# Re-spacing of the side-job table, the second norm and router slots, and the SP queue's q/k copies

A Trainium2 kernel in raw Bass, reviewed for correctness before it was run.

## The reference

~~~python
import numpy as np
import jax
import jax.numpy as jnp
def _softmax(x, axis=-1):
    return jax.nn.softmax(x, axis=axis)
def _gelu(x):
    return jax.nn.gelu(x, approximate=True)
def _silu(x):
    return jax.nn.silu(x)
def _sigmoid(x):
    return jax.nn.sigmoid(x)
def _layernorm(x, axis=-1, eps=1e-05):
    m = jnp.mean(x, axis=axis, keepdims=True)
    v = jnp.var(x, axis=axis, keepdims=True)
    return (x - m) / jnp.sqrt(v + eps)
def _scatter_add(tgt, idx, src, axis=0):
    return tgt.at[idx].add(src)
def _segment_sum(src, seg, n):
    return jax.ops.segment_sum(src, seg, n)
kernel_name = 'mk_flamingo_gated_d1_seqx_r4_7cdfb2'
def setup_inputs(seed: int=0):
    np.random.seed(seed)
    _w = jnp.asarray
    def _rec_inputs():
        import jax
        import jax.numpy as jnp
        _rk = jax.random.key(seed)
        x = -0.0002928 + 1 * jax.random.normal(jax.random.fold_in(_rk, 1), (8, 512, 256), jnp.float32)
        _lenS = 512 - jax.random.randint(jax.random.fold_in(_rk, 7), (8,), 0, max(1, 512 // 4) + 1, jnp.int32)
        _lenS2 = 512 - jax.random.randint(jax.random.fold_in(_rk, 8), (8,), 0, max(1, 512 // 4) + 1, jnp.int32)
        _ctx_512P = jax.random.normal(jax.random.fold_in(_rk, 11), (8, 16, 128), jnp.float32)
        _ctx_512c = jax.random.dirichlet(jax.random.fold_in(_rk, 511), 0.3 * jnp.ones((16,), jnp.float32), (8, 512))
        _ctx_512t = jnp.einsum('bsk,bkd->bsd', _ctx_512c, _ctx_512P)
        _ctx_512t = _ctx_512t * jax.lax.rsqrt(jnp.mean(jnp.square(_ctx_512t)) + 1e-12) * 0.953939
        ctx_512 = -1.52775e-05 + 0.999936 * (_ctx_512t + 0.3 * jax.random.normal(jax.random.fold_in(_rk, 611), (8, 512, 128), jnp.float32))
        _g = jax.random.normal(jax.random.fold_in(_rk, 9001), (2, 1), jnp.float32)
        _g = jnp.sign(_g) * jnp.maximum(jnp.abs(_g), 1.0) + (_g == 0) * 1.0
        g_xattn = _g[0]
        g_ffn = _g[1]
        return (x, ctx_512, g_xattn, g_ffn)
    x, ctx_512, g_xattn, g_ffn = _rec_inputs()
    def _L0_xattn_setup():
        import jax, jax.numpy as jnp
        import numpy as np
        NUM_HEADS = 16
        HEAD_DIM = 64
        Q_DIM = 256
        KV_DIM = 128
        INNER = NUM_HEADS * HEAD_DIM
        key = jax.random.key(seed)
        ks = jax.random.split(key, 7)
        B, N, M = (32, 128, 512)
        q = jax.random.normal(ks[0], (B, N, Q_DIM), dtype=jnp.float32)
        kv = jax.random.normal(ks[1], (B, M, KV_DIM), dtype=jnp.float32)
        Wq = jax.random.normal(ks[2], (Q_DIM, INNER), dtype=jnp.float32) / np.sqrt(Q_DIM)
        Wk = jax.random.normal(ks[3], (KV_DIM, INNER), dtype=jnp.float32) / np.sqrt(KV_DIM)
        Wv = jax.random.normal(ks[4], (KV_DIM, INNER), dtype=jnp.float32) / np.sqrt(KV_DIM)
        Wo = jax.random.normal(ks[5], (INNER, Q_DIM), dtype=jnp.float32) / np.sqrt(INNER)
        bo = jax.random.normal(ks[6], (Q_DIM,), dtype=jnp.float32) * 0.01
        return {'q': q, 'kv': kv, 'Wq': Wq, 'Wk': Wk, 'Wv': Wv, 'Wo': Wo, 'bo': bo}
    _L0_xattn_all = _L0_xattn_setup()
    _L0_xattn_in = {k: v for k, v in _L0_xattn_all.items() if k in ('Wq', 'Wk', 'Wv', 'Wo', 'bo')}
    del _L0_xattn_all
    def _L0_ffn_setup():
        import jax, jax.numpy as jnp
        import numpy as np
        TOP_K = 2
        N_EXPERTS = 8
        key = jax.random.key(seed)
        k1, k2, k3, k4 = jax.random.split(key, 4)
        B, C, L, O, E = (8, 1024, 256, 256, N_EXPERTS)
        scale = 1.0 / np.sqrt(L)
        return {'x': jax.random.normal(k1, (B, C, L), dtype=jnp.float32), 'gate_w': jax.random.normal(k2, (E, L), dtype=jnp.float32) * scale, 'expert_w': jax.random.normal(k3, (E, O, L), dtype=jnp.float32) * scale, 'expert_b': jax.random.normal(k4, (E, O), dtype=jnp.float32) * scale}
    _L0_ffn_all = _L0_ffn_setup()
    _L0_ffn_in = {k: v for k, v in _L0_ffn_all.items() if k in ('gate_w', 'expert_w', 'expert_b')}
    del _L0_ffn_all
    return {'x': x, 'ctx_512': ctx_512, 'g_xattn': g_xattn, 'g_ffn': g_ffn, 'L0_xattn_Wq': _L0_xattn_in['Wq'], 'L0_xattn_Wk': _L0_xattn_in['Wk'], 'L0_xattn_Wv': _L0_xattn_in['Wv'], 'L0_xattn_Wo': _L0_xattn_in['Wo'], 'L0_xattn_bo': _L0_xattn_in['bo'], 'L0_ffn_gate_w': _L0_ffn_in['gate_w'], 'L0_ffn_expert_w': _L0_ffn_in['expert_w'], 'L0_ffn_expert_b': _L0_ffn_in['expert_b']}
def reference(x, ctx_512, g_xattn, g_ffn, L0_xattn_Wq, L0_xattn_Wk, L0_xattn_Wv, L0_xattn_Wo, L0_xattn_bo, L0_ffn_gate_w, L0_ffn_expert_w, L0_ffn_expert_b):
    import jax
    import jax.numpy as jnp
    def _L0_xattn_ref(q, kv, Wq, Wk, Wv, Wo, bo):
        import jax, jax.numpy as jnp
        import numpy as np
        NUM_HEADS = 16
        HEAD_DIM = 64
        Q_DIM = 256
        KV_DIM = 128
        INNER = NUM_HEADS * HEAD_DIM
        B, N, _ = q.shape
        M = kv.shape[1]
        scale = HEAD_DIM ** (-0.5)
        qh = (q @ Wq).reshape(B, N, NUM_HEADS, HEAD_DIM).transpose(0, 2, 1, 3)
        kh = (kv @ Wk).reshape(B, M, NUM_HEADS, HEAD_DIM).transpose(0, 2, 1, 3)
        vh = (kv @ Wv).reshape(B, M, NUM_HEADS, HEAD_DIM).transpose(0, 2, 1, 3)
        scores = jnp.einsum('bhnd,bhmd->bhnm', qh, kh) * scale
        attn = jax.nn.softmax(scores, axis=-1)
        out = jnp.einsum('bhnm,bhmd->bhnd', attn, vh)
        out = out.transpose(0, 2, 1, 3).reshape(B, N, INNER)
        return out @ Wo + bo
    def _L0_ffn_ref(x, gate_w, expert_w, expert_b):
        import jax, jax.numpy as jnp
        import numpy as np
        TOP_K = 2
        N_EXPERTS = 8
        B, C, L = x.shape
        E, O, _ = expert_w.shape
        xt = x.reshape(-1, L)
        router_logits = jnp.einsum('tl,el->te', xt, gate_w)
        probs = jax.nn.softmax(router_logits.astype(jnp.float32), axis=-1)
        routing_weights, selected = jax.lax.top_k(probs, TOP_K)
        comb = jnp.sum(jax.nn.one_hot(selected, E, dtype=routing_weights.dtype) * routing_weights[..., None], axis=1)
        comb = comb.astype(x.dtype)
        out = jnp.zeros((xt.shape[0], O), dtype=x.dtype)
        for e in range(E):
            ye = xt @ expert_w[e].T + expert_b[e]
            out = out + ye * comb[:, e:e + 1]
        return out.reshape(B, C, O)
    x = x + jnp.tanh(g_xattn[0]) * _L0_xattn_ref(_layernorm(x, axis=-1), ctx_512, L0_xattn_Wq, L0_xattn_Wk, L0_xattn_Wv, L0_xattn_Wo, L0_xattn_bo)
    x = x + jnp.tanh(g_ffn[0]) * _L0_ffn_ref(_layernorm(x, axis=-1), L0_ffn_gate_w, L0_ffn_expert_w, L0_ffn_expert_b)
    return x
_drawn_inputs = setup_inputs
def setup_inputs(seed=0):
    import zlib
    import numpy as np
    out = dict(_drawn_inputs(seed))
    spreads = {}
    factors = {}
    for name, (base, spread) in spreads.items():
        noise = np.random.default_rng([zlib.crc32(name.encode()), seed]).standard_normal(out[name].shape)
        drawn = base * np.exp(spread * noise) if base else spread * noise
        out[name] = jnp.asarray(drawn.astype(out[name].dtype))
    for name, factor in factors.items():
        out[name] = (out[name] * factor).astype(out[name].dtype)
    return out
~~~

## The kernel before

This version passed the check below.

Parts that the change does not touch are left out, as marked.

~~~python
import math
from contextlib import ExitStack
import concourse.bass as bass
from concourse import mybir
F32 = mybir.dt.float32
F32R = mybir.dt.float32r
F16 = mybir.dt.float16
ALU = mybir.AluOpType
ACT = mybir.ActivationFunctionType
AX = mybir.AxisListType
P = 128
BATCHES, TOKENS, DIM = 8, 512, 256
CTX, HEADS, HEAD = 128, 16, 64
INNER = HEADS * HEAD
EXPERTS = 8
TT = TOKENS // P
LC = DIM // P
PAIRS = HEADS // 2
HALVES = INNER // 512
EC = EXPERTS * DIM // 512
GROUP = 2
EPS = 1e-5
SCALE = HEAD ** -0.5
P_SHIFT = 7 * math.log(2.0)
V_RANGE = 30000.0
ROUNDS = PAIRS // GROUP
MT = TT // 2
HH = HEADS // HALVES
PRO, FIRST, LOOP, LAST, EPI = "pro", "first", "loop", "last", "epi"
PLACED = {
    (0, 0): [("v", 0, 0)], (0, 1): [("v", 1, 0), ("v", 2, 0)], (0, 2): [("q", 2)], (0, 3): [("k", 2)],
    (1, 0): [("v", 3, 0)], (1, 2): [("ot", 7)],
    (2, 0): [("wo", 3, 0)], (2, 1): [("wo", 3, 1)], (2, 2): [("q", 3)], (2, 3): [("k", 3)],
    (3, 1): [("v", 0, 1)], (3, 2): [("ot", 0)], (3, 3): [("v", 1, 1)],
    (4, 1): [("x2t", 0), ("x2t", 1)], (4, 2): [("q", 4), ("k", 4)], (4, 3): [("router",)],
    (5, 1): [("logits",)], (5, 2): [("ot", 1)], (5, 3): [("v", 2, 1)],
    (6, 1): [("q", 5), ("k", 5)], (6, 2): [("wo", 0, 0)], (6, 3): [("wo", 0, 1)],
    (7, 1): [("expert", 0, 0)], (7, 2): [("ot", 2)], (7, 3): [("expert", 0, 1), ("gates",)],
    (8, 0): [("v", 3, 1)], (8, 1): [("q", 6)], (8, 2): [("bias", 1), ("expert", 0, 2)], (8, 3): [("k", 6)],
    (9, 0): [("bias", 0)], (9, 1): [("expert", 0, 3), ("bound",)], (9, 2): [("ot", 3)], (9, 3): [("expert", 1, 0)],
    (10, 0): [("expert", 1, 1)], (10, 1): [("q", 7)], (10, 2): [("wo", 1, 0)], (10, 3): [("k", 7)],
    (11, 0): [("expert", 1, 2), ("xt", 0)], (11, 1): [("wo", 1, 1)], (11, 2): [("ot", 4)],
    (11, 3): [("xt", 1), ("expert", 1, 3)],
    (12, 0): [("expert", 2, 0)], (12, 1): [("q", 0)], (12, 2): [("expert", 2, 1)], (12, 3): [("k", 0)],
    (13, 0): [("expert", 2, 2)], (13, 1): [("expert", 2, 3)], (13, 2): [("ot", 5)], (13, 3): [("expert", 3, 0)],
    (14, 0): [("expert", 3, 1)], (14, 1): [("q", 1)], (14, 2): [("wo", 2, 0)], (14, 3): [("k", 1)],
    (15, 0): [("expert", 3, 2)], (15, 1): [("wo", 2, 1)], (15, 2): [("ot", 6)], (15, 3): [("expert", 3, 3)],
}
VALUES_SLOT = 0
VALUES_BACK = 2
NORMALISE_SLOT = 1
PE_ORDER = (
    ('scores maximum values jobs',
     'maximum scores jobs values',
     'scores maximum values jobs',
     'maximum scores jobs values'),
    ('scores maximum values jobs',
     'maximum scores jobs values',
     'scores values maximum jobs',
     'maximum scores jobs values'))
ACT_ORDER = (
    ('hi exp copy',
     'copy hi exp',
     'hi exp copy',
     'hi exp copy'),
    ('hi copy exp',
     'copy hi exp',
     'hi exp copy',
     'exp hi copy'))
DVE_ORDER = (
    ('normalise whole maximum lo',
     'normalise whole maximum lo',
     'normalise whole maximum lo',
     'lo normalise maximum whole'),
    ('normalise whole maximum lo',
     'normalise whole maximum lo',
     'normalise whole lo maximum',
     'lo normalise maximum whole'))
LN2_AT, LN2_APPLY_AT = (3, 0), (3, 2)
LN2_POWER_AT = (3, 0)
LOGITS_AT = (5, 3)
ROUTE_SLOTS = [(5, 3), (6, 0), (6, 1), (6, 2), (6, 3), (7, 0)]
BOUND_AT = (9, 0)
LN1_AT, LN1_APPLY_AT = (8, 1), (10, 0)
LN1_POWER_AFTER = 8
KV_HI_AT, KV_LO_AT = (11, 1), (11, 2)
LOOPED = 3
SLOTS = 3
def jobs_of(kind, h, t):
    jobs = PLACED.get((h, t), [])
    absent = {FIRST: [("ot", PAIRS - 1)] + [("wo", ROUNDS - 1, j) for j in range(MT)] + EXPERT_JOBS,
              LOOP: [], LAST: NEXT_JOBS}[kind]
    return [name for name in jobs if name not in absent]
NEXT_JOBS = [("xt", 0), ("xt", 1), ("q", 0), ("k", 0), ("q", 1), ("k", 1), ("bound",)]
SUMMED = [name for _at in sorted(PLACED) for name in PLACED[_at] if name[0] in ("bias", "expert")]
EXPERT_JOBS = [name for _at in sorted(PLACED) for name in PLACED[_at]
               if name[0] in ("x2t", "router", "logits", "gates", "bias", "expert")]
BEFORE_GATES = [name for name in EXPERT_JOBS if name[0] == "expert"][TT - 1]
LAST_JOBS = [name for name in EXPERT_JOBS if name[0] not in ("gates", "bias")]
LAST_JOBS[LAST_JOBS.index(BEFORE_GATES) + 1:LAST_JOBS.index(BEFORE_GATES) + 1] = [("gates",)]
LAST_JOBS[-3:-3] = [("bias", 0), ("bias", 1)]
assert LAST_JOBS[-1] == SUMMED[-1]
JOBS = {PRO: NEXT_JOBS, EPI: [("ot", PAIRS - 1)] + [("wo", ROUNDS - 1, j) for j in range(MT)] + LAST_JOBS}
for _kind in (FIRST, LOOP, LAST):
    JOBS[_kind] = [name for _h in range(HEADS) for _t in range(TT) for name in jobs_of(_kind, _h, _t)]
SPLIT = ("q", "k", "v", "xt", "ot", "x2t")
HI = {kind: [n for n in names if n[0] in SPLIT] for kind, names in JOBS.items()}
BANKS = 3
EXTRA_BANKS = 4
assert len(JOBS[LOOP]) % BANKS == 0
def maximum_at(kind, h, t):
    g, u = (h + 1, t + TT // 2) if t < TT // 2 else (h + 2, t - TT // 2)
    return (g, u) if g < HEADS or kind != LAST else None
def taken_in(kind, h, t):
    names = jobs_of(kind, *((h, t - 1) if t else (h - 1, TT - 1))) if (h, t) != (0, 0) else []
    return names + (jobs_of(kind, h, t) if (h, t) == (HEADS - 1, TT - 1) else [])
class Iteration:
    def __init__(self, kind, b, turn):
        self.kind, self.b, self.turn = kind, b, turn
    def head_slot(self, h):
        return 2 * ((PAIRS * self.turn + h // 2) % SLOTS) + h % 2
    def pair_slot(self, name):
        ahead = PAIRS if self.kind != PRO and name in NEXT_JOBS else 0
        return self.head_slot(2 * (name[1] + ahead))
    def copied(self, p):
        return 4 * self.b + p // 2
    def start(self, lists):
        n = {kind: len(names) for kind, names in lists.items()}
        return {PRO: 0, FIRST: n[PRO], LOOP: (self.b - 1) * n[LOOP] + (n[PRO] + n[FIRST]),
                LAST: n[PRO] + n[FIRST] + (BATCHES - 2) * n[LOOP],
                EPI: n[PRO] + n[FIRST] + (BATCHES - 2) * n[LOOP] + n[LAST]}[self.kind]
    def done(self, lists, name):
        return self.start(lists) + (lists[self.kind].index(name) + 1)
    def done_before(self, lists, name):
# ... lines 135 to 156 left out
def build(nc, x, kv_t, g_xattn, g_ffn, wq, wk, wv, wo, bo, gate_t, expert_t, expert_b, out):
# ... lines 158 to 161 left out
    with ctx:
        def sb(name, shape, dt=F32):
            return ctx.enter_context(nc.sbuf_tensor(name, shape, dt))
        def bank(name):
            return ctx.enter_context(nc.psum_tensor(name, [P, 512], F32))
        def sem(name):
            return ctx.enter_context(nc.semaphore(name))
# ... lines 169 to 191 left out
        QA = sb("QA", [P, 2 * SLOTS, TOKENS], F32R)
        QB = sb("QB", [P, 4, TOKENS], F32R)
        KA = sb("KA", [P, 2 * SLOTS, TOKENS], F32R)
        KB = sb("KB", [P, 4, TOKENS], F32R)
# ... lines 196 to 225 left out
        MX = [bank("MX0"), bank("MX1")]
        ST = [bank("ST0"), bank("ST1")]
        MB = [bank(f"MB{n}") for n in range(BANKS)]
        PV = bank("PV")
        SHARED = MB + MX + ST
# ... lines 231 to 264 left out
        block = ctx.enter_context(nc.Block())
        def tile_count(b, h, t):
            return b * (HEADS * TT) + (h * TT + t + 1)
        def st_bank(h, t):
# ... lines 269 to 281 left out
        def early_pair(it, p):
            return it.kind == FIRST and p < 2
        late = [(wo[256 * k:256 * (k + 1), :].rearrange("(c p) n -> p c n", p=P),
                 wo_s[:, 0, 2 * k:2 * k + 2, :], wo_s[:, 1, 2 * k:2 * k + 2, :]) for k in range(PAIRS // 2)]
        late += [(expert_t[P * c:P * (c + 1), 512 * k:512 * (k + 1)],
                  ex_s[:, 0, c, 512 * k:512 * (k + 1)], ex_s[:, 1, c, 512 * k:512 * (k + 1)])
                 for c in range(LC) for k in range(EC)]
        def late_raw(n):
            raw = late_stage[:, 512 * (n % 2):512 * (n % 2 + 1)]
            return raw.rearrange("p (c n) -> p c n", c=2) if n < PAIRS // 2 else raw
        CONST_POOL = EXPERTS + 5
        CONST_DVE = 3
        def run(engine, step=None, slot=None, before=None, after=None):
            def turn(it):
                if before:
                    before(it)
                for h in range(HEADS):
                    if step:
                        step(it, h)
                    for t in range(TT if slot else 0):
                        slot(it, h, t)
                if after:
                    after(it)
            turn(Iteration(FIRST, 0, 0))
            with engine.Fori(0, (BATCHES - 2) // LOOPED) as n:
                for k in range(LOOPED):
                    turn(Iteration(LOOP, n * LOOPED + (k + 1), (k + 1) % LOOPED))
            turn(Iteration(LAST, BATCHES - 1, (BATCHES - 1) % LOOPED))
        @block.sync
        def _(sp):
            sp.dma_start(xin[:, :, :], x_v[:, 0:TT, :]).then_inc(x_in, 16)
            sp.dma_start(kvin[:, :], kv_v[:, 0, :]).then_inc(kv_in, 16)
            sp.dma_start(stage_q[:, :, early], wq_v[:, :, early]).then_inc(wq_in, 16)
            sp.dma_start(stage_k, wk).then_inc(wk_in, 16)
            sp.dma_start(stage_q[:, :, rest], wq_v[:, :, rest]).then_inc(wq_rest_in, 16)
            sp.dma_start(stage_v, wv).then_inc(wv_in, 16)
            sp.dma_start(gates[:, 0:1], g_xattn.partition_broadcast(P)).then_inc(small_in, 16)
            sp.dma_start(gates[:, 1:2], g_ffn.partition_broadcast(P)).then_inc(small_in, 16)
            sp.dma_start(bo_t[:, :], bo.partition_broadcast(P)).then_inc(small_in, 16)
            sp.dma_start(eb[:, :], expert_b).then_inc(small_in, 16)
            sp.dma_start(gt_f[:, :, :], gate_t.rearrange("(c p) e -> p c e", p=P)).then_inc(small_in, 16)
            def copy_early(it, name):
                kind, p = name
                heads = slice(2 * p, 2 * p + 2)
                dst, src, copied = ((QA[HEAD:P, heads, :], QA[0:HEAD, heads, :], qa_in) if kind == "q" else
                                    (KB[0:HEAD, heads, :], KA[0:HEAD, heads, :], kb_in))
                sp.wait_ge(job_hi, it.done(HI, name))
                sp.dma_start(dst.bitcast(F32), src.bitcast(F32)).then_inc(copied[p % 2], 16)
            def copy_first(it, name):
                kind, p = name
                s = it.pair_slot(name)
                sp.wait_ge(job_hi, it.done(HI, name))
                for i in range(2):
                    rows = slice(HEAD * i, HEAD * (i + 1))
                    if kind == "q":
                        sp.dma_start(QA[0:HEAD, s + i, :].bitcast(F32), q_hl[rows, 0, :].bitcast(F32))\
                          .then_inc(qa_in[p % 2], 16)
                        sp.dma_start(QA[HEAD:P, s + i, :].bitcast(F32), q_hl[rows, 0, :].bitcast(F32))\
                          .then_inc(qa_in[p % 2], 16)
                    else:
                        sp.dma_start(KA[0:HEAD, s + i, :].bitcast(F32), k_hl[rows, 0, :].bitcast(F32))\
                          .then_inc(ka_in[p % 2], 16)
                if kind == "k":
                    sp.wait_ge(job_free, it.done(JOBS, name) + BANKS)
                    for i in range(2):
                        rows = slice(HEAD * i, HEAD * (i + 1))
                        sp.dma_start(KA[HEAD:P, s + i, :].bitcast(F32), k_hl[rows, 1, :].bitcast(F32))\
                          .then_inc(ka_in[p % 2], 16)
            def copy_second(it, h):
                p = h // 2 + 1
                sp.wait_ge(st_ready, tile_count(it.b, h - 1, TT - 1))
                for i in range(2):
                    rows = slice(HEAD * i, HEAD * (i + 1))
                    sp.dma_start(KB[0:HEAD, 2 * (p % 2) + i, :].bitcast(F32), k_hl[rows, 0, :].bitcast(F32))\
                      .then_inc(kb_in[p % 2], 16)
                    sp.dma_start(QB[0:HEAD, 2 * (p % 2) + i, :].bitcast(F32), q_hl[rows, 1, :].bitcast(F32))\
                      .then_inc(qb_in[p % 2], 16)
            def row(it, h, t):
                sp.wait_ge(max_free, tile_count(it.b, h, t) + 2)
                sp.dma_start(QB[HEAD:HEAD + 1, h % 4, t * P:(t + 1) * P].bitcast(F32),
                             nmax[:, h % 2, t:t + 1].bitcast(F32), allow_slow_non_contiguous=True)\
                  .then_inc(row_in[h % 2], 16)
            pro = Iteration(PRO, 0, 0)
            for name in [name for name in JOBS[PRO] if name[0] in "qk"]:
                if name == ("q", 1):
                    for t in range(TT):
                        row(pro, 0, t)
                copy_early(pro, name)
            for t in range(TT // 2):
                row(pro, 1, t)
            def before(it):
                if it.kind != LAST:
                    sp.wait_ge(kmax_step, it.b + 1)
                    sp.wait_ge(kv_hi, it.b + 1)
                    sp.wait_ge(kv_lo, it.b + 1)
                    sp.dma_start(kvin[:, :], kv_v[:, bass.ds(it.b + 1, 1), :].rearrange("c a k -> c (a k)"))\
                      .then_inc(kv_in, 16)
            def step(it, h):
                if it.kind == FIRST and h < len(late):
                    if h >= 2:
                        sp.wait_ge(late_lo, h - 1)
                    sp.dma_start(late_raw(h), late[h][0]).then_inc(late_in[h % 2], 16)
                for t in range(TT):
                    if h % 2 == 0 and t == 0 and not (it.kind == FIRST and h == 0) and \
                            not (it.kind == LAST and h == HEADS - 2):
                        copy_second(it, h)
                    if maximum_at(it.kind, h, t):
                        row(it, *maximum_at(it.kind, h, t))
                    for kind, later in (("q", 1), ("k", 2)):
                        n = h * TT + t - later
                        for name in taken_in(it.kind, n // TT, n % TT) if n >= 0 else []:
                            if name[0] == kind:
                                copy_first(it, name)
                if h == 5 and it.kind != LAST:
                    sp.wait_ge(ln1_done, it.b + 1)
                    sp.wait_ge(x_bias, it.b + 1)
                    sp.dma_start(xin[:, :, :], x_v[:, bass.ds(it.b * TT + TT, TT), :]).then_inc(x_in, 16)
            def after(it):
                if it.kind != FIRST:
                    store(it)
            def store(it):
                m = it.b - 1
                sp.wait_ge(job_free, it.done(JOBS, SUMMED[-1]) + BANKS)
                sp.dma_start(out_v[:, bass.ds(m * TT, TT), :], acc[:, :, :]).then_inc(y_out, 16)
            run(sp, step, before=before, after=after)
            store(Iteration(EPI, BATCHES, BATCHES % LOOPED))
            sp.wait_ge(y_out, 16 * BATCHES + 16)
        @block.gpsimd
        def _(pool):
            pool.memset(ident[:, :], 0.0).then_inc(const_pool, 1)
            for e in range(EXPERTS):
                pool.memset(order[:, e:e + 1], float(EXPERTS - e)).then_inc(const_pool, 1)
            pool.memset(minus_half[:, :], -0.5).then_inc(const_pool, 1)
            pool.memset(v_s[:, 0, :, :, HEAD:HEAD + 1], 1.0).then_inc(const_pool, 1)
            pool.memset(v_s[:, 1, :, :, HEAD:HEAD + 1], 0.0).then_inc(const_pool, 1)
            pool.wait_ge(const_pool, EXPERTS + 4)
            pool.affine_select(out=ident[:, :], in_=ident[:, :], compare_op=ALU.not_equal, fill=1.0, base=0,
                               pattern=[[-1, P]], channel_multiplier=1).then_inc(const_pool, 1)
            def power(n, var, rstd_done, shift_done):
                pool.wait_ge(var, n)
                pool.tensor_tensor(rstd[:, :], ve[:, :], minus_half[:, :], ALU.pow).then_inc(rstd_done, 1)
                pool.wait_ge(rstd_done, n)
                pool.tensor_tensor(shift[:, :], less[:, :], rstd[:, :], ALU.mult).then_inc(shift_done, 1)
            power(1, ln1_var, ln1_rstd, ln1_shift)
            pool.wait_ge(w_hi, 2)
            pool.tensor_tensor(wk_s[:, 1, :], stage_k, wk_s[:, 0, :].bitcast(F32), ALU.subtract).then_inc(w_lo, 1)
            pool.wait_ge(w_hi, 3)
            pool.tensor_tensor(wv_s[:, 1, :], stage_v, wv_s[:, 0, :].bitcast(F32), ALU.subtract).then_inc(w_lo, 1)
            pool.wait_ge(w_hi, 5)
            pool.tensor_tensor(gt_s[:, 1, :, :], gt_f[:, :, :], gt_s[:, 0, :, :].bitcast(F32), ALU.subtract)\
                .then_inc(w_lo, 1)
            def step(it, h):
                for t in range(TT):
                    pool.wait_ge(p_hi, tile_count(it.b, h, t))
                    pool.tensor_tensor(p_s[:, h % 2, 1, t, :], pf[:, t, :], p_s[:, h % 2, 0, t, :], ALU.subtract)\
                        .then_inc(p_lo, 1)
                    if (h, t) == LN2_POWER_AT and it.kind != FIRST:
                        power(it.b, ln2_var, ln2_rstd, ln2_shift)
                    if (h, t) == KV_LO_AT and it.kind != LAST:
                        pool.wait_ge(kv_hi, it.b + 2)
                        pool.tensor_tensor(kv_s[:, 1, :], kvin[:, :], kv_s[:, 0, :].bitcast(F32), ALU.subtract)\
                            .then_inc(kv_lo, 1)
                if h == 3:
# ... lines 445 to 447 left out
                    else:
                        pool.wait_ge(job_free, it.done(JOBS, ("wo", ROUNDS - 1, MT - 1)) + BANKS)
                    pool.tensor_tensor(x2[:, :, :], xin[:, :, :],
                                       bo_t[:, :].unsqueeze(1).broadcast_to([P, TT, DIM]), ALU.add)\
# ... lines 452 to 457 left out
        def _(act):
# ... lines 459 to 464 left out
            def take_hi(it, name):
                act.wait_ge(job_ready, it.done(JOBS, name))
                m = SHARED[it.bank(name)]
                kind = name[0]
                if kind in ("q", "k") and it.kind != PRO:
                    p = name[1]
                    if name == ("q", 2):
                        act.wait_ge(job_free, it.start(JOBS) + BANKS)
                    elif kind == "q":
                        act.wait_ge(job_free, it.done(JOBS, ("q", (p - 1) % PAIRS)) + BANKS)
                    before = p - 1 if p >= 2 else p - 1 + PAIRS
                    if not early_pair(it, before):
                        if kind == "q":
                            act.wait_ge(qa_in[before % 2], qa_count(it, before))
                        else:
                            act.wait_ge(ka_in[before % 2], ka_count(it, before))
                            act.wait_ge(kb_in[before % 2], kb_count(it, before))
                    last = act.activation((q_hl if kind == "q" else k_hl)[:, 0, :], m[:, :], ACT.Copy)
                elif kind in ("q", "k"):
# ... lines 484 to 492 left out
                else:
                    t, g = name[1:3]
                    act.wait_ge(scale_done, it.b + 1)
                    last = act.activation(v_s[:, 0, t, g * HH:(g + 1) * HH, 0:HEAD],
                                          m[:, :].rearrange("p (h d) -> p h d", d=HEAD), ACT.Copy,
                                          scale=v_mul[:, 0:1])
                last.then_inc(job_hi, 1)
            pro = Iteration(PRO, 0, 0)
            for name in HI[PRO]:
                if name == ("q", 0):
# ... lines 503 to 507 left out
                    act.activation(gt_s[:, 0, :, :], gt_f[:, :, :], ACT.Copy).then_inc(w_hi, 1)
                    act.activation(tg[:, :], gates[:, :], ACT.Tanh).then_inc(tanh_done, 1)
                take_hi(pro, name)
            act.wait_ge(wq_lo, 2)
            act.wait_ge(w_lo, 2)
            def slot(it, h, t):
                b, kind = it.b, it.kind
                if (h, t) == KV_HI_AT and kind != LAST:
                    act.wait_ge(kv_in, 16 * b + 32)
                    act.wait_ge(job_ready, it.done(JOBS, ("k", PAIRS - 1)))
                    act.activation(kv_s[:, 0, :], kvin[:, :], ACT.Copy).then_inc(kv_hi, 1)
                for part in ACT_ORDER[h % 2][t].split():
# ... lines 520 to 523 left out
                    elif part == "exp":
                        act.wait_ge(st_ready, tile_count(b, h, t))
                        act.wait_ge(p_lo, tile_count(b, h - 1, t) + TT)
                        act.activation(pf[:, t, :], st_bank(h, t)[:, :], ACT.Exp, bias=P_SHIFT, scale=SCALE)\
                           .then_inc(st_free, 1)
# ... lines 529 to 533 left out
                if kind != FIRST and (h, t) == LN2_APPLY_AT:
                    act.wait_ge(job_free, it.start(JOBS) + BANKS)
                    normed(acc, b, ln2_shift, ln2_done)
                if kind != LAST and (h, t) == LN1_APPLY_AT:
                    act.wait_ge(job_free, it.start(JOBS) + BANKS if kind == FIRST else
                                it.done(JOBS, ("bias", 0)) + BANKS)
                    normed(xin, b + 2, ln1_shift, ln1_done)
# ... lines 541 to 545 left out
            def probabilities(b, h, t):
                act.wait_ge(st_free, tile_count(b, h, t) + 2)
                if t == 0:
                    act.wait_ge(pv_ready, head_count(b, h - 2) + 2)
                act.activation(p_s[:, h % 2, 0, t, :], pf[:, t, :], ACT.Copy).then_inc(p_hi, 1)
            def normed(src, n, shift_done, done):
                act.wait_ge(shift_done, n)
                for t in range(TT):
                    last = act.activation(xn[:, t, :], src[:, t, :], ACT.Identity, bias=shift[:, t:t + 1],
                                          scale=rstd[:, t:t + 1])
                last.then_inc(done, 1)
            def logit_exp(m):
                act.wait_ge(lg_shift, m + 1)
# ... lines 559 to 565 left out
        def _(dve):
            dve.memset(ones[:, :], 1.0).then_inc(job_free, BANKS)
            dve.memset(rden[:, :], 0.0).then_inc(max_free, 2)
            dve.memset(r1[:, :], 0.0).then_inc(st_free, 2)
# ... lines 570 to 572 left out
            dve.memset(p2[:, :, :], 0.0).then_inc(y_out, 16)
            dve.memset(KB[HEAD:HEAD + 1, :, :].bitcast(F32), 1.0).then_inc(const_dve, 1)
            def statistics(src, n, count, var):
                for t in range(TT):
                    last = dve.bn_stats(stats[:, t, :], src[:, t, :])
# ... lines 578 to 585 left out
                dve.tensor_scalar(ve[:, :], mv[:, :, 1], EPS, None, ALU.add).then_inc(var, 1)
            def apply(src, rstd_done, count, done):
                dve.wait_ge(rstd_done, count)
                for t in range(TT):
                    last = dve.tensor_scalar(xn[:, t, :], src[:, t, :], mv[:, t, 0:1], rstd[:, t:t + 1],
                                             ALU.subtract, ALU.mult)
                last.then_inc(done, 1)
            def bound(b):
                dve.wait_ge(kv_in, 16 * b + 16)
# ... lines 595 to 602 left out
            def take(it, name):
                m = SHARED[it.bank(name)]
                kind = name[0]
                if kind not in SPLIT:
                    dve.wait_ge(job_ready, it.done(JOBS, name))
                if kind == "wo":
                    _, r, j = name
# ... lines 610 to 624 left out
                elif kind == "bias":
                    j = name[1]
                    dve.wait_ge(job_free, it.done(JOBS, it.summed_before(name)) + BANKS)
                    last = dve.tensor_tensor(acc[:, 2 * j:2 * j + 2, :], m[:, :].rearrange("p (a n) -> p a n", a=2),
                                             acc[:, 2 * j:2 * j + 2, :], ALU.add)
                elif kind == "expert":
# ... lines 631 to 633 left out
                    else:
                        dve.wait_ge(job_free, it.done(JOBS, it.summed_before(name)) + BANKS)
                    for i in range(2):
                        last = dve.scalar_tensor_tensor(acc[:, t, :], m[:, DIM * i:DIM * (i + 1)],
# ... lines 638 to 642 left out
                if kind not in SPLIT:
                    last.then_inc(job_free, 1)
                    if kind == "bound":
                        dve.wait_ge(job_free, it.done(JOBS, name) + BANKS)
                        dve.reciprocal(v_mul[:, :], v_div[:, :]).then_inc(scale_done, 1)
                        dve.wait_ge(scale_done, 1 if it.kind == PRO else it.b + 2)
                    return
                dve.wait_ge(job_hi, it.done(HI, name))
                if kind in ("q", "k") and it.kind != PRO:
                    p = name[1]
                    before = p - 1 if p >= 2 else p - 1 + PAIRS
                    hl = q_hl if kind == "q" else k_hl
                    if not early_pair(it, before):
                        if kind == "q":
                            dve.wait_ge(qb_in[before % 2], qb_count(it, before))
                        else:
                            dve.wait_ge(ka_in[before % 2], ka_count(it, before))
                    last = dve.tensor_tensor(hl[:, 1, :], m[:, :], hl[:, 0, :].bitcast(F32), ALU.subtract)
                elif kind == "q":
# ... lines 662 to 679 left out
                else:
                    t, g = name[1:3]
                    last = dve.scalar_tensor_tensor(v_s[:, 1, t, g * HH:(g + 1) * HH, 0:HEAD],
                                                    m[:, :].rearrange("p (h d) -> p h d", d=HEAD), v_mul[:, 0:1],
                                                    v_s[:, 0, t, g * HH:(g + 1) * HH, 0:HEAD],
                                                    ALU.mult, ALU.subtract)
                last.then_inc(job_free, 1)
            def maximum(b, h, t):
                dve.wait_ge(max_ready, tile_count(b, h, t))
                if t == 0 and not (isinstance(b, int) and b == 0 and h < 2):
                    dve.wait_ge(row_in[h % 2], row_count(b, h) - 16 * TT)
# ... lines 691 to 732 left out
            def slot(it, h, t):
# ... lines 734 to 757 left out
                if kind != FIRST:
                    if (h, t) in ROUTE_SLOTS:
                        route(it, 1 + ROUTE_SLOTS.index((h, t)))
                    if (h, t) == LN2_AT:
                        dve.wait_ge(job_free, it.done(JOBS, ("wo", ROUNDS - 1, MT - 1)) + BANKS)
                        second_norm(b - 1, b + 1)
                if kind != LAST:
# ... lines 765 to 774 left out
            GATE_STEPS = 17
            def over(v):
                return v[:, :].unsqueeze(2).broadcast_to([P, TT, EXPERTS])
            def route(it, part):
                m = it.b - 1
                n = [(0, 1, 4, 7, 10, 13, 16)[part]]
                def then(ins):
                    n[0] += 1
                    ins.then_inc(gate_step, 1)
                    dve.wait_ge(gate_step, m * GATE_STEPS + n[0])
                def candidates(src):
                    then(dve.tensor_reduce(r1[:, :], src[:, :, :], AX.X, ALU.max))
                    then(dve.tensor_tensor(w1[:, :, :], src[:, :, :], over(r1), ALU.is_equal))
# ... lines 788 to 792 left out
                if part == 0:
                    dve.wait_ge(job_free, it.done(JOBS, ("logits",)) + BANKS)
                    then(dve.tensor_reduce(r1[:, :], m1[:, :, :], AX.X, ALU.max, negate=True))
                    dve.tensor_tensor(logit[:, :, :], m1[:, :, :], over(r1), ALU.add).then_inc(lg_shift, 1)
# ... lines 797 to 819 left out
            for name in JOBS[EPI]:
                take(epi, name)
                if name == ("wo", ROUNDS - 1, MT - 1):
                    dve.wait_ge(job_free, epi.done(JOBS, name) + BANKS)
                    second_norm(BATCHES - 1, BATCHES)
                    apply(acc, ln2_rstd, BATCHES, ln2_done)
# ... lines 826 to 829 left out
        def _(pe):
            def parts(dst, terms):
                n = 3 * len(terms)
                k = 0
# ... lines 834 to 838 left out
            def tile(t):
                return slice(t * P, (t + 1) * P)
            def turned(bank_, src):
                for t in range(TT):
                    last = pe.transpose(bank_[:, tile(t)], src(t), ident[:, :])
                return last
            def produce(it, name):
# ... lines 846 to 855 left out
                elif kind == "wo":
                    pe.wait_ge(job_free, it.done(JOBS, ("ot", name[1] * GROUP + GROUP - 1)) + BANKS)
                    if it.kind == FIRST:
                        pe.wait_ge(late_lo, PAIRS // 2)
# ... lines 860 to 869 left out
                elif kind in ("router", "logits"):
                    before = {"router": ("x2t", LC - 1), "logits": ("router",)}[kind]
                    pe.wait_ge(job_free, it.done(JOBS, before) + BANKS)
                elif kind == "gates":
                    pe.wait_ge(comb_ready, it.b)
                elif kind == "bias":
                    pe.wait_ge(job_free, it.done(JOBS, ("gates",)) + BANKS)
                elif kind == "q" and it.kind != PRO and name[1] == 0:
                    pe.wait_ge(job_free, it.done(JOBS, ("xt", LC - 1)) + BANKS)
                pe.wait_ge(job_free, it.free_wait(name))
                if kind == "xt":
                    c = name[1]
# ... lines 882 to 928 left out
            def maximum(it, h, t):
                s = it.head_slot(h)
                pe.wait_ge(max_free, tile_count(it.b, h, t))
                pe.matmul(MX[t % 2][:, :], QA[:, s, tile(t)], KA[:, s, :], start=True, stop=True)\
                  .then_inc(max_ready, 1)
            def scores(it, h, t):
                b, s = it.b, it.head_slot(h)
                pe.wait_ge(st_free, tile_count(b, h, t))
                pe.matmul(st_bank(h, t)[:, :], KA[:, s, tile(t)], QA[:, s, :], start=True, stop=False)
                if t == 0:
                    pe.wait_ge(row_in[h % 2], row_count(b, h))
                pe.matmul(st_bank(h, t)[:, :], KB[0:HEAD + 1, h % 4, tile(t)], QB[0:HEAD + 1, h % 4, :],
                          start=False, stop=True).then_inc(st_ready, 1)
            def values(b, h):
                pe.wait_ge(p_lo, tile_count(b, h, TT - 1) + TT)
                pe.wait_ge(o_ready, head_count(b, h))
                for t in range(TT):
# ... lines 946 to 953 left out
            for name in JOBS[PRO]:
                if name == ("q", 0):
                    pe.wait_ge(wq_lo, 1)
                    pe.wait_ge(job_free, pro.done(JOBS, ("xt", LC - 1)) + BANKS)
                    pe.wait_ge(kv_lo, 1)
                if name == ("k", 0):
                    pe.wait_ge(w_lo, 1)
                if name == ("q", 1):
                    pe.wait_ge(job_free, pro.done(JOBS, ("k", 0)) + BANKS)
                    pe.wait_ge(qa_in[0], 16)
                    for t in range(TT):
                        maximum(pro, 0, t)
# ... lines 966 to 969 left out
            def slot(it, h, t):
                b, kind = it.b, it.kind
                p = h // 2
                if h % 2 == 0 and t == 0:
                    pe.wait_ge(kb_in[p % 2], kb_count(it, p))
                    if not early_pair(it, p):
                        pe.wait_ge(qb_in[p % 2], qb_count(it, p))
                for part in PE_ORDER[h % 2][t].split():
                    if part == "scores":
                        scores(it, h, t)
                    elif part == "maximum":
                        if maximum_at(kind, h, t):
                            if h % 2 == 0 and t == TT // 2:
                                following = h // 2 + 1
                                if early_pair(it, following):
                                    pe.wait_ge(job_free, it.start(JOBS) + BANKS)
                                else:
                                    pe.wait_ge(ka_in[following % 2], ka_count(it, following))
                                pe.wait_ge(qa_in[following % 2], qa_count(it, following))
                            maximum(it, *maximum_at(kind, h, t))
                    elif part == "values":
                        if t == VALUES_SLOT and (h >= VALUES_BACK or kind != FIRST):
                            if h % HH == VALUES_BACK:
                                pe.wait_ge(job_free, it.done(JOBS, ("v", TT - 1, h // HH)) + BANKS)
                            values(b, h - VALUES_BACK)
                    elif part == "jobs":
# ... lines 996 to 1003 left out
def kernel(x, ctx_512, g_xattn, g_ffn, L0_xattn_Wq, L0_xattn_Wk, L0_xattn_Wv, L0_xattn_Wo, L0_xattn_bo,
# ... lines 1005 to 1020 left out
    aps = {n: nc.dram_tensor(n, a.shape, mybir.dt.from_np(a.dtype), kind="ExternalInput").ap()
           for n, a in ins.items()}
    out = nc.dram_tensor("out", (BATCHES, TOKENS, DIM), F32, kind="ExternalOutput").ap()
# ... lines 1024 to 1027 left out
~~~

## The change

The change spreads side jobs so that fewer slots carry two at once: q and k of a pair move to separate slots, transposes and projections shift, and the last expert job comes earlier in the final head. The second norm's statistics start one slot sooner, and the router chain moves one slot later to follow its logits. On the SP queue, each pair's q and k copies are cut into halves issued in successive slots, so that short row copies are not held behind a burst of long ones.

~~~diff
--- before.py
+++ after.py
@@ -30,22 +30,22 @@
 PLACED = {
     (0, 0): [("v", 0, 0)], (0, 1): [("v", 1, 0), ("v", 2, 0)], (0, 2): [("q", 2)], (0, 3): [("k", 2)],
     (1, 0): [("v", 3, 0)], (1, 2): [("ot", 7)],
     (2, 0): [("wo", 3, 0)], (2, 1): [("wo", 3, 1)], (2, 2): [("q", 3)], (2, 3): [("k", 3)],
-    (3, 1): [("v", 0, 1)], (3, 2): [("ot", 0)], (3, 3): [("v", 1, 1)],
-    (4, 1): [("x2t", 0), ("x2t", 1)], (4, 2): [("q", 4), ("k", 4)], (4, 3): [("router",)],
-    (5, 1): [("logits",)], (5, 2): [("ot", 1)], (5, 3): [("v", 2, 1)],
-    (6, 1): [("q", 5), ("k", 5)], (6, 2): [("wo", 0, 0)], (6, 3): [("wo", 0, 1)],
-    (7, 1): [("expert", 0, 0)], (7, 2): [("ot", 2)], (7, 3): [("expert", 0, 1), ("gates",)],
+    (3, 1): [("v", 0, 1)], (3, 2): [("v", 1, 1)], (3, 3): [("ot", 0)],
+    (4, 1): [("x2t", 0), ("x2t", 1)], (4, 2): [("q", 4)], (4, 3): [("k", 4)],
+    (5, 0): [("router",)], (5, 1): [("v", 2, 1)], (5, 2): [("logits",)], (5, 3): [("ot", 1)],
+    (6, 1): [("wo", 0, 0)], (6, 2): [("q", 5)], (6, 3): [("k", 5)],
+    (7, 0): [("wo", 0, 1)], (7, 1): [("expert", 0, 0)], (7, 2): [("expert", 0, 1)], (7, 3): [("ot", 2), ("gates",)],
     (8, 0): [("v", 3, 1)], (8, 1): [("q", 6)], (8, 2): [("bias", 1), ("expert", 0, 2)], (8, 3): [("k", 6)],
     (9, 0): [("bias", 0)], (9, 1): [("expert", 0, 3), ("bound",)], (9, 2): [("ot", 3)], (9, 3): [("expert", 1, 0)],
     (10, 0): [("expert", 1, 1)], (10, 1): [("q", 7)], (10, 2): [("wo", 1, 0)], (10, 3): [("k", 7)],
     (11, 0): [("expert", 1, 2), ("xt", 0)], (11, 1): [("wo", 1, 1)], (11, 2): [("ot", 4)],
     (11, 3): [("xt", 1), ("expert", 1, 3)],
     (12, 0): [("expert", 2, 0)], (12, 1): [("q", 0)], (12, 2): [("expert", 2, 1)], (12, 3): [("k", 0)],
     (13, 0): [("expert", 2, 2)], (13, 1): [("expert", 2, 3)], (13, 2): [("ot", 5)], (13, 3): [("expert", 3, 0)],
     (14, 0): [("expert", 3, 1)], (14, 1): [("q", 1)], (14, 2): [("wo", 2, 0)], (14, 3): [("k", 1)],
-    (15, 0): [("expert", 3, 2)], (15, 1): [("wo", 2, 1)], (15, 2): [("ot", 6)], (15, 3): [("expert", 3, 3)],
+    (15, 0): [("expert", 3, 2)], (15, 1): [("expert", 3, 3)], (15, 2): [("ot", 6)], (15, 3): [("wo", 2, 1)],
 }
 VALUES_SLOT = 0
 VALUES_BACK = 2
 NORMALISE_SLOT = 1
@@ -75,12 +75,12 @@
     ('normalise whole maximum lo',
      'normalise whole maximum lo',
      'normalise whole lo maximum',
      'lo normalise maximum whole'))
-LN2_AT, LN2_APPLY_AT = (3, 0), (3, 2)
+LN2_AT, LN2_APPLY_AT = (2, 3), (3, 2)
 LN2_POWER_AT = (3, 0)
-LOGITS_AT = (5, 3)
-ROUTE_SLOTS = [(5, 3), (6, 0), (6, 1), (6, 2), (6, 3), (7, 0)]
+LOGITS_AT = (6, 0)
+ROUTE_SLOTS = [(6, 0), (6, 1), (6, 2), (6, 3), (7, 0), (7, 1)]
 BOUND_AT = (9, 0)
 LN1_AT, LN1_APPLY_AT = (8, 1), (10, 0)
 LN1_POWER_AFTER = 8
 KV_HI_AT, KV_LO_AT = (11, 1), (11, 2)
@@ -326,37 +326,37 @@
                 dst, src, copied = ((QA[HEAD:P, heads, :], QA[0:HEAD, heads, :], qa_in) if kind == "q" else
                                     (KB[0:HEAD, heads, :], KA[0:HEAD, heads, :], kb_in))
                 sp.wait_ge(job_hi, it.done(HI, name))
                 sp.dma_start(dst.bitcast(F32), src.bitcast(F32)).then_inc(copied[p % 2], 16)
-            def copy_first(it, name):
+            def copy_first(it, name, part):
                 kind, p = name
                 s = it.pair_slot(name)
-                sp.wait_ge(job_hi, it.done(HI, name))
+                if kind == "q":
+                    if part == 0:
+                        sp.wait_ge(job_hi, it.done(HI, name))
+                    rows = slice(HEAD * part, HEAD * (part + 1))
+                    sp.dma_start(QA[0:HEAD, s + part, :].bitcast(F32), q_hl[rows, 0, :].bitcast(F32))\
+                      .then_inc(qa_in[p % 2], 16)
+                    sp.dma_start(QA[HEAD:P, s + part, :].bitcast(F32), q_hl[rows, 0, :].bitcast(F32))\
+                      .then_inc(qa_in[p % 2], 16)
+                else:
+                    if part == 0:
+                        sp.wait_ge(job_hi, it.done(HI, name))
+                    else:
+                        sp.wait_ge(job_free, it.done(JOBS, name) + BANKS)
+                    to = slice(HEAD * part, HEAD * (part + 1))
+                    sp.dma_start(KA[to, s, :].bitcast(F32), k_hl[0:HEAD, part, :].bitcast(F32))\
+                      .then_inc(ka_in[p % 2], 16)
+                    sp.dma_start(KA[to, s + 1, :].bitcast(F32), k_hl[HEAD:P, part, :].bitcast(F32))\
+                      .then_inc(ka_in[p % 2], 16)
+            def copy_second(it, h, kind):
+                p = h // 2 + 1
+                dst, src, copied = (QB, q_hl[:, 1, :], qb_in) if kind == "q" else (KB, k_hl[:, 0, :], kb_in)
+                if kind == "q":
+                    sp.wait_ge(st_ready, tile_count(it.b, h - 1, TT - 1))
                 for i in range(2):
-                    rows = slice(HEAD * i, HEAD * (i + 1))
-                    if kind == "q":
-                        sp.dma_start(QA[0:HEAD, s + i, :].bitcast(F32), q_hl[rows, 0, :].bitcast(F32))\
-                          .then_inc(qa_in[p % 2], 16)
-                        sp.dma_start(QA[HEAD:P, s + i, :].bitcast(F32), q_hl[rows, 0, :].bitcast(F32))\
-                          .then_inc(qa_in[p % 2], 16)
-                    else:
-                        sp.dma_start(KA[0:HEAD, s + i, :].bitcast(F32), k_hl[rows, 0, :].bitcast(F32))\
-                          .then_inc(ka_in[p % 2], 16)
-                if kind == "k":
-                    sp.wait_ge(job_free, it.done(JOBS, name) + BANKS)
-                    for i in range(2):
-                        rows = slice(HEAD * i, HEAD * (i + 1))
-                        sp.dma_start(KA[HEAD:P, s + i, :].bitcast(F32), k_hl[rows, 1, :].bitcast(F32))\
-                          .then_inc(ka_in[p % 2], 16)
-            def copy_second(it, h):
-                p = h // 2 + 1
-                sp.wait_ge(st_ready, tile_count(it.b, h - 1, TT - 1))
-                for i in range(2):
-                    rows = slice(HEAD * i, HEAD * (i + 1))
-                    sp.dma_start(KB[0:HEAD, 2 * (p % 2) + i, :].bitcast(F32), k_hl[rows, 0, :].bitcast(F32))\
-                      .then_inc(kb_in[p % 2], 16)
-                    sp.dma_start(QB[0:HEAD, 2 * (p % 2) + i, :].bitcast(F32), q_hl[rows, 1, :].bitcast(F32))\
-                      .then_inc(qb_in[p % 2], 16)
+                    sp.dma_start(dst[0:HEAD, 2 * (p % 2) + i, :].bitcast(F32),
+                                 src[HEAD * i:HEAD * (i + 1), :].bitcast(F32)).then_inc(copied[p % 2], 16)
             def row(it, h, t):
                 sp.wait_ge(max_free, tile_count(it.b, h, t) + 2)
                 sp.dma_start(QB[HEAD:HEAD + 1, h % 4, t * P:(t + 1) * P].bitcast(F32),
                              nmax[:, h % 2, t:t + 1].bitcast(F32), allow_slow_non_contiguous=True)\
@@ -381,18 +381,21 @@
                     if h >= 2:
                         sp.wait_ge(late_lo, h - 1)
                     sp.dma_start(late_raw(h), late[h][0]).then_inc(late_in[h % 2], 16)
                 for t in range(TT):
-                    if h % 2 == 0 and t == 0 and not (it.kind == FIRST and h == 0) and \
-                            not (it.kind == LAST and h == HEADS - 2):
-                        copy_second(it, h)
+                    second = h % 2 == 0 and not (it.kind == FIRST and h == 0) and \
+                        not (it.kind == LAST and h == HEADS - 2)
+                    if second and t == 0:
+                        copy_second(it, h, "q")
                     if maximum_at(it.kind, h, t):
                         row(it, *maximum_at(it.kind, h, t))
-                    for kind, later in (("q", 1), ("k", 2)):
+                    if second and t == 1:
+                        copy_second(it, h, "k")
+                    for kind, part, later in (("q", 0, 1), ("q", 1, 2), ("k", 0, 2), ("k", 1, 3)):
                         n = h * TT + t - later
                         for name in taken_in(it.kind, n // TT, n % TT) if n >= 0 else []:
                             if name[0] == kind:
-                                copy_first(it, name)
+                                copy_first(it, name, part)
                 if h == 5 and it.kind != LAST:
                     sp.wait_ge(ln1_done, it.b + 1)
                     sp.wait_ge(x_bias, it.b + 1)
                     sp.dma_start(xin[:, :, :], x_v[:, bass.ds(it.b * TT + TT, TT), :]).then_inc(x_in, 16)
~~~

## The check

The check is the build for the chip, then a run in the instruction-level simulator with its race detector on. The run must end, and the outputs must be finite and agree with the reference within bounds. The ways it can end:

A. it passes
B. a data race: two accesses to the same memory (SBUF, PSUM or DRAM) that nothing orders, a PSUM bank conflict among them
C. a semaphore race: a wait that different increments can meet, or an increment or clear that is not ordered with a wait and can change what the wait sees
D. deadlock or hang: instructions wait on each other for ever, whether the build finds the cycle, the simulator stops, or the run times out
E. NaN or inf turns up in an output or on the way
F. wrong values: finite, but they differ from the reference by more than the check allows
G. a read of memory that was never written or still holds another tile's data, or an access out of bounds
H. the build refuses the kernel: no space, an operand or instruction that the hardware rules do not allow, or a check of the builder such as low-precision accumulation
I. the chip stops the program with an error

## The review, before the run

**Job set.** The same names appear in `PLACED` before and after, so `len(JOBS[LOOP]) % BANKS` holds. `SUMMED` keeps its order and still ends in `("expert", 3, 3)`, so `LAST_JOBS` is unchanged.

**Copy counts.** Per pair, `qa_in` got four DMAs and now gets two per part, again 64. `ka_in` gets two plus two, also 64. `kb_in` and `qb_in` get two each. The new k form `KA[to, s, :]` from `k_hl[0:HEAD, part, :]` covers the same four blocks as before. Safe.

**Copy ordering.** k1 is placed at (14,3) and taken at step 60, so its parts go out at steps 62 and 63, inside the iteration. k4 goes out at (5,2) and (5,3), before `copy_second` at h=6 and PE's wait at (6,2). k5 goes out at (7,2) and (7,3), before (8,2). Part 1 of q has no wait of its own, but SP already waited on `job_hi` in part 0. `copy_second(…, "k")` follows the q call and its `st_ready` wait on the same queue. `q_hl` and `k_hl` are overwritten only after the `qa_in`, `ka_in`, `kb_in` and `qb_in` waits. Safe.

**Second norm.** `("wo", 3, 1)` is placed at (2,1) and taken at (2,2). Statistics at (2,3) still wait on its `job_free`. Pool's power and ACT's apply keep their slots. Safe.

**Router.** Router, logits and the route parts all move one slot. Logits is taken at (5,3), and `LOGITS_AT` and the first route slot are both (6,0). The last route part is at (7,1), expert 0,0 is taken at (7,2), and gates waits on `comb_ready` at (7,3). No wait cycle was found.

**Bank rotation.** With three banks, each new job's predecessor three places back is taken in an earlier slot. For example, `q 5` at (6,2) follows logits taken at (5,3), and gates follows expert 0,0 taken at (7,2). No deadlock.

**Mixed slot.** (7,3) now holds `ot 2` then `gates`, a split job before a whole one, taken where DVE's order names `whole` first. The old (11,3), `xt 1` then `expert 1,3`, has the same shape and passed, so the left-out slot code presumably keeps list order.

**v halves and normalised output.** Half-1 v jobs still follow the last values of the previous batch in PE order. `ot 0`, `ot 1` and `ot 2` are taken at (4,0), (6,0) and (8,0), before the next pair's normalise in slot 1. Safe.

**Transposed output buffer: the least trusted place.** A `wo` job of round r reads the split transposes of pairs 2r and 2r+1. Its visible wait for them is `it.done(JOBS, ("ot", name[1] * GROUP + GROUP - 1))`. That says the inputs have arrived, but it does not hold back the next round's transposes from replacing them.

In the old table both `wo` jobs of a round always preceded the next round's first `ot`:
- wo 0,1 at (6,3), ot 2 at (7,2)
- wo 1,1 at (11,1), ot 4 at (11,2)
- wo 2,1 at (15,1), ot 6 at (15,2)
- wo 3,1 at (2,1), ot 0 at (3,2)

Because the `ot` matmul followed on PE, its `job_ready` implied that the old reads had finished. A buffer of `GROUP` = 2 pairs needs those reads finished before it is overwritten.

The new row 15 puts `ot 6` at (15,2) and `wo 2,1` at (15,3). With two slots, pair 6 reuses pair 4's slot. At (15,3) ACT splits `ot 6` behind its exp, once `job_ready` has reached it, and DVE then writes the low part. Meanwhile PE reads pair 4 for `wo 2,1`. The `wo 2,1` waits cover `ot 5` and, by the three-bank rotation, expert 3,2. Neither orders its read against the `ot 6` writes, and neither side waits for the other. FIRST already reaches this, and `wo 2,1` could also multiply pair 6's data by pair 4's weights.

The declaration is left out, so four slots would make this safe. SBUF looks nearly full from the visible tiles, and the old adjacency suggests two.

**Store.** `store` waits for expert 3,3, now earlier; nothing later in the row writes `acc`. Safe.

Chances: A 30, B 55, C 2, D 5, E 1, F 4, G 1, H 1, I 1.

Forecast: B

## The result

The version failed with a data race.

~~~text
RaceCondition: Single-core race (core 0)
WRITE(ot_s) without proper synchronization with prior op READ(ot_s) which is PE instruction #1092, but this WRITE is only synchronized with PE instructions through #1090.
Prior Instruction I-11706 :  PE Matmult out=[dt.float32@MB1_set:[[512, 128], [1, 256]]] in=[dt.float32r@wo_s_set+3072:[[4096, 128], [1, 256]], dt.float32r@ot_s_set+256:[[2048, 128], [1, 128]]] start_tensor_calc=False stop_tensor_calc=False tile_size=(128, 128) tile_position=(0, 0) 
Current Instruction I-3665 : ACT Activation wait:S[job_ready]>=46 out=[dt.float32r@ot_s_set:[[2048, 128], [1, 512]]] in=[dt.float32@MB0_set:[[512, 128], [1, 512]], 0, 1, 0] func=ActivationFunctionType.Copy  update:S[job_hi]++1
~~~

## The repair

A later version passed the same check. Against the failing version:

~~~diff
--- before.py
+++ after.py
@@ -37,20 +37,20 @@
     (6, 1): [("wo", 0, 0)], (6, 2): [("q", 5)], (6, 3): [("k", 5)],
     (7, 0): [("wo", 0, 1)], (7, 1): [("expert", 0, 0)], (7, 2): [("expert", 0, 1)], (7, 3): [("ot", 2), ("gates",)],
     (8, 0): [("v", 3, 1)], (8, 1): [("q", 6)], (8, 2): [("bias", 1), ("expert", 0, 2)], (8, 3): [("k", 6)],
     (9, 0): [("bias", 0)], (9, 1): [("expert", 0, 3), ("bound",)], (9, 2): [("ot", 3)], (9, 3): [("expert", 1, 0)],
     (10, 0): [("expert", 1, 1)], (10, 1): [("q", 7)], (10, 2): [("wo", 1, 0)], (10, 3): [("k", 7)],
     (11, 0): [("expert", 1, 2), ("xt", 0)], (11, 1): [("wo", 1, 1)], (11, 2): [("ot", 4)],
     (11, 3): [("xt", 1), ("expert", 1, 3)],
     (12, 0): [("expert", 2, 0)], (12, 1): [("q", 0)], (12, 2): [("expert", 2, 1)], (12, 3): [("k", 0)],
     (13, 0): [("expert", 2, 2)], (13, 1): [("expert", 2, 3)], (13, 2): [("ot", 5)], (13, 3): [("expert", 3, 0)],
-    (14, 0): [("expert", 3, 1)], (14, 1): [("q", 1)], (14, 2): [("wo", 2, 0)], (14, 3): [("k", 1)],
-    (15, 0): [("expert", 3, 2)], (15, 1): [("expert", 3, 3)], (15, 2): [("ot", 6)], (15, 3): [("wo", 2, 1)],
+    (14, 0): [("expert", 3, 1)], (14, 1): [("q", 1)], (14, 2): [("wo", 2, 0)], (14, 3): [("k", 1), ("expert", 3, 2)],
+    (15, 0): [("expert", 3, 3)], (15, 1): [("wo", 2, 1)], (15, 2): [("ot", 6)],
 }
 VALUES_SLOT = 0
 VALUES_BACK = 2
 NORMALISE_SLOT = 1
 PE_ORDER = (
     ('scores maximum values jobs',
      'maximum scores jobs values',
      'scores maximum values jobs',
      'maximum scores jobs values'),
~~~

## Why

**The fault.** In row 15 of `PLACED` the change puts `(15, 2): [("ot", 6)], (15, 3): [("wo", 2, 1)]`. Before, `wo 2,1` stood at (15, 1), ahead of `ot 6`. `wo 2,1` still has to read the transposed outputs of pairs 4 and 5. `ot 6` begins the next round, and its data goes into the place pair 4 holds.

**Tying the message to the jobs.** JOBS[PRO] has 7 names. In FIRST the absent names are `ot 7`, `wo 3,0`, `wo 3,1` and all of EXPERT_JOBS. Counting the rest in table order gives `wo 2,0` as 37th, `k 1` as 38th, `ot 6` as 39th and `wo 2,1` as 40th. So `ot 6` completes at 7 + 39 = 46, the `wait:S[job_ready]>=46` of the write. Counting jobs over three banks from zero gives MB0 for `ot 6` and MB1 for `wo 2,1`, as printed.

The addresses agree. A row of `wo_s` is 4096 elements, two halves of eight chunks of 256. Offset 3072 is 2048 + 4 × 256, the low half of chunk 4, which is pair 4. `ot_s+256` starts at token 256, the first token of j = 1. The write covers `ot_s` elements 0 to 511, the high part of a slot. A row of 2048 elements holds two pairs of 512 tokens with high and low parts, so there is no room for four pairs.

**Order of events.** In code order on PE, `ot 6` is issued last in (15, 2). In (15, 3) come a maximum, two scores matmuls and then `wo 2,1`. ACT takes `ot 6` in (15, 3) under 'exp hi copy'. Its exp waits for `st_ready` of (15, 3), which the second scores matmul raises. The wait printed on its copy is 46, which `ot 6` raises and which stands before `wo 2,1` in PE's code order. If #1090 is that second scores matmul, #1091 and #1092 are the first two matmuls of `wo 2,1`; this fits, but the message does not name them. No wait makes ACT's write follow #1092. The visible wait of `wo 2,1`, on `("ot", name[1] * GROUP + GROUP - 1)`, says that pair 5 has arrived. It does not hold pair 6 back.

**The repair.** The curing part is `(15, 1): [("wo", 2, 1)], (15, 2): [("ot", 6)]`. In FIRST, `wo 2,1` becomes count 46 and `ot 6` count 47. The PE issues and finishes matmuls in program order (the Trainium skill, "TensorE: Matmul & The Clock Gate"). So `job_ready` at 47 means the reads by `wo 2,1` are over. The fault is cured, not hidden: one existing wait now covers the reuse.

Moving `expert 3,2` to (14, 3) and `expert 3,3` to (15, 0) frees the slot (15, 1). The `SUMMED` order is unchanged. The SP copy halves, the second norm and the router slots stay as the change made them in the version that passed, so they did not cause this report.

**Not settled.** The lines of `parts` and of the `ot` take are left out, so it is open whether #1091 reads the same bytes. DVE's low-part write, placed first in 'lo normalise maximum whole', appears to have the same hazard but is not in the message. Whether values would have been wrong in this timing was not run. Swapping only `ot 6` and `wo 2,1` between (15, 2) and (15, 3) would restore the same order; not run.

## On a chip

Harm is possible: the Trainium skill's "Trainium Architecture — The Big Picture" says engines run in parallel and that unsynchronised access to the same memory is a real hazard. By the code, `wo 2,1` could multiply pair 4's weights by pair 6's data and give wrong sums for tokens 256 to 511, with no semaphore to prevent it. Whether chip timing would make the accesses overlap was not run.

## The review in hindsight

The review was right, in both letter and place. What decided it was treating the wait of `wo` as a statement about its inputs only ("it does not hold back the next round's transposes from replacing them"). It then listed, round by round, where the last `wo` and the next `ot` stood in the old table, and found that the new row 15 turned that order over. The engines it named, PE reading pair 4 and ACT splitting `ot 6`, are the two in the message.

One detail does not carry over to FIRST. The review gives the bank predecessor of `wo 2,1` as expert 3,2, which holds in LOOP and LAST, and then says FIRST already reaches the race. The expert jobs are absent in FIRST, so three places back there is `wo 2,0`. Neither job orders the read against the write, so the conclusion stands.

The slot count of `ot_s` was left open because its declaration is left out. The row of 2048 in the message closes it.

## What to carry to other kernels

When jobs are moved in a schedule table, list for each reused buffer the last reader of the old contents and the first writer of the new, and check that their order has not turned over. A wait for inputs protects the reader's data from being late, not from being replaced. Where a writer waits only for its own producer's count on one in-order engine, that count protects that engine's reads of the old contents only if they are issued before that producer. A table edit can remove such an order without touching a single wait.
